# A change to a kernel

A Trainium2 kernel in raw Bass. Each change is traced through the code before it is run; then its result is given, and at the end why.

## The inputs

From the reference program:

~~~python
kernel_name = 'mk_conv_seq_d1_conv_nchw256_r4_849ad8'
_drawn_inputs = setup_inputs
def setup_inputs(seed: int=0):
    np.random.seed(seed)
    _w = jnp.asarray
    def _rec_inputs():
        import jax
        import jax.numpy as jnp
        _gk = jax.random.key(seed)
        x = -0.0003957 + 1 * jax.random.normal(jax.random.fold_in(_gk, 1), (16, 64, 56, 56), jnp.float32)
        return x
    x = _rec_inputs()
    def _L0_conv_setup():
        import jax, jax.numpy as jnp
        import numpy as np
        EPS = 1e-05
        CG_GROUPS = 4
        CG_ALPHA = 2.0
        def conv3x3(x, w, stride=1):
            return jax.lax.conv_general_dilated(x, w, window_strides=(stride, stride), padding=((1, 1), (1, 1)), dimension_numbers=('NCHW', 'OIHW', 'NCHW'))
        def qconv_cg(x, w, theta):
            cin = x.shape[1]
            base = cin // CG_GROUPS
            yp = conv3x3(x[:, :base], w[:, :base])
            yr = conv3x3(x[:, base:], w[:, base:])
            d = jax.nn.sigmoid(CG_ALPHA * (yp - theta[None, :, None, None]))
            return yp + d * yr
        def bn(x, gamma, beta, mean, var):
            inv = gamma * jax.lax.rsqrt(var + EPS)
            return x * inv[None, :, None, None] + (beta - mean * inv)[None, :, None, None]
        key = jax.random.key(seed)
        k0, k1, k2 = jax.random.split(key, 3)
        C = 64
        x = jax.random.normal(k0, (16, C, 56, 56), jnp.float32)
        scale = 1.0 / np.sqrt(C * 9)
        w_a = jax.random.normal(k1, (C, C, 3, 3), jnp.float32) * scale
        w_b = jax.random.normal(k2, (C, C, 3, 3), jnp.float32) * scale
        z = jnp.zeros((C,), jnp.float32)
        o = jnp.ones((C,), jnp.float32)
        return dict(x=x, w_a=w_a, theta_a=z, gamma_a=o, beta_a=z, mean_a=z, var_a=o, w_b=w_b, theta_b=z, gamma_b=o, beta_b=z, mean_b=z, var_b=o)
    _L0_conv_all = _L0_conv_setup()
    _L0_conv_in = {k: v for k, v in _L0_conv_all.items() if k in ('w_a', 'theta_a', 'gamma_a', 'beta_a', 'mean_a', 'var_a', 'w_b', 'theta_b', 'gamma_b', 'beta_b', 'mean_b', 'var_b')}
    del _L0_conv_all
    return {'x': x, 'L0_conv_w_a': _L0_conv_in['w_a'], 'L0_conv_theta_a': _L0_conv_in['theta_a'], 'L0_conv_gamma_a': _L0_conv_in['gamma_a'], 'L0_conv_beta_a': _L0_conv_in['beta_a'], 'L0_conv_mean_a': _L0_conv_in['mean_a'], 'L0_conv_var_a': _L0_conv_in['var_a'], 'L0_conv_w_b': _L0_conv_in['w_b'], 'L0_conv_theta_b': _L0_conv_in['theta_b'], 'L0_conv_gamma_b': _L0_conv_in['gamma_b'], 'L0_conv_beta_b': _L0_conv_in['beta_b'], 'L0_conv_mean_b': _L0_conv_in['mean_b'], 'L0_conv_var_b': _L0_conv_in['var_b']}
def setup_inputs(seed=0):
    import zlib
    import numpy as np
    out = dict(_drawn_inputs(seed))
    spreads = {'L0_conv_theta_a': (0.0, 0.428),
     'L0_conv_gamma_a': (1.0, 0.2),
     'L0_conv_beta_a': (0.0, 0.1),
     'L0_conv_mean_a': (0.0, 0.1),
     'L0_conv_var_a': (1.0, 0.2),
     'L0_conv_theta_b': (0.0, 0.352),
     'L0_conv_gamma_b': (1.0, 0.2),
     'L0_conv_beta_b': (0.0, 0.1),
     'L0_conv_mean_b': (0.0, 0.1),
     'L0_conv_var_b': (1.0, 0.2)}
    factors = {}
    for name, (base, spread) in spreads.items():
        noise = np.random.default_rng([zlib.crc32(name.encode()), seed]).standard_normal(out[name].shape)
        drawn = base * np.exp(spread * noise) if base else spread * noise
        out[name] = jnp.asarray(drawn.astype(out[name].dtype))
    for name, factor in factors.items():
        out[name] = (out[name] * factor).astype(out[name].dtype)
    return out
~~~

## The kernel

This version passes the check below.

~~~python
from contextlib import ExitStack
import concourse.bass as bass
from concourse import mybir
ALU = mybir.AluOpType
ACT = mybir.ActivationFunctionType
F32 = mybir.dt.float32
F32R = mybir.dt.float32r
P = 128
EPS = 1e-5
ALPHA = 2.0
GROUPS = 4
TAPS = 3
RING = 4
BANK = 512
def gated_conv_pair_kernel(nc, x, w_a, theta_a, gamma_a, beta_a, mean_a, var_a,
                           w_b, theta_b, gamma_b, beta_b, mean_b, var_b, out):
    B, C, H, W = x.shape
    assert 2 * C == P and H % 8 == 0
    BASE = C // GROUPS
    MID = 2 * BASE
    SLOTS = H // 2
    HALF = SLOTS // 2
    BLK = HALF // 2
    N = BLK * W
    PADW = W + 2
    assert N <= BANK and 4 * MID == P and 8 * BASE == P
    with ExitStack() as ctx:
        def sb(name, shape, dt=F32):
            return ctx.enter_context(nc.sbuf_tensor(name, shape, dt))
        def sem(name):
            return ctx.enter_context(nc.semaphore(name))
        x_pair = sb("x_pair", [P, RING * SLOTS * W])
        h_pair = sb("h_pair", [P, SLOTS, W])
        win_mid = [sb(f"win_mid{k}", [P, SLOTS, W]) for k in range(2)]
        win_be = [sb(f"win_be{k}", [P, SLOTS, W]) for k in range(2)]
        mid_hi = [sb(f"mid_hi{k}", [P, SLOTS, PADW], F32R) for k in range(2)]
        mid_lo = [sb(f"mid_lo{k}", [P, SLOTS, PADW], F32R) for k in range(2)]
        base_hl = [sb(f"base_hl{k}", [P, SLOTS, PADW], F32R) for k in range(2)]
        last_lh = [sb(f"last_lh{k}", [P, SLOTS, PADW], F32R) for k in range(2)]
        base_hh = [sb(f"base_hh{k}", [P, SLOTS, PADW], F32R) for k in range(2)]
        last_hh = [sb(f"last_hh{k}", [P, SLOTS, PADW], F32R) for k in range(2)]
        gate = sb("gate", [P, 2, 2, N])
        gated = sb("gated", [P, 2, 2, N])
        mixed = sb("mixed", [P, 2, 2, N])
        rows_out = sb("rows_out", [P, HALF, 2, W])
        w_nat = [sb(f"w_nat{k}", [C, C, TAPS, TAPS]) for k in range(2)]
        SECTIONS = ((BASE, MID), (0, BASE), (C - BASE, BASE))
        w_pad = [[sb(f"w_pad{k}_{t}", [C, TAPS, TAPS + 2, n]) for t, (c0, n) in enumerate(SECTIONS)]
                 for k in range(2)]
        w_hi = [[sb(f"w_hi{k}_{t}", [P, TAPS, P], F32R) for t in range(3)] for k in range(2)]
        w_lo = [[sb(f"w_lo{k}_{t}", [P, TAPS, P], F32R) for t in range(3)] for k in range(2)]
        w_two = [[sb(f"w_two{k}_{t}", [P, P], F32R) for t in range(1, 3)] for k in range(2)]
        ident = sb("ident", [C, C])
        prm_rows = sb("prm_rows", [10, P])
        prm = sb("prm", [P, 2, 5])
        veps = sb("veps", [P, 2])
        rvar = sb("rvar", [P, 2])
        rstd0 = sb("rstd0", [P, 2])
        sq = sb("sq", [P, 2])
        corr = sb("corr", [P, 2])
        rstd = sb("rstd", [P, 2])
        inv = sb("inv", [P, 2])
        mi = sb("mi", [P, 2])
        shift = sb("shift", [P, 2])
        gate_bias = sb("gate_bias", [P, 2])
        psum = ctx.enter_context(nc.psum_tensor("acc", [P, 8, BANK], F32))
        w_landed = [sem(f"w_landed{c}") for c in "ab"]
        prm_landed = sem("prm_landed")
        ident_ready = sem("ident_ready")
        wpad_ready = sem("wpad_ready")
        wt_ready = sem("wt_ready")
        whi_ready = sem("whi_ready")
        wlo_ready = sem("wlo_ready")
        prmdup_ready = sem("prmdup_ready")
        prmT_ready = sem("prmT_ready")
        rvar_ready = sem("rvar_ready")
        rstd0_ready = sem("rstd0_ready")
        prm_chain = sem("prm_chain")
        consts_ready = sem("consts_ready")
        edges_zero = sem("edges_zero")
        x_landed = sem("x_landed")
        win_landed = [sem(f"win_landed{c}") for c in "ab"]
        hi_ready = [sem(f"hi_ready{c}") for c in "ab"]
        lo_ready = [sem(f"lo_ready{c}") for c in "ab"]
        hh_landed = [[sem(f"hh_landed{c}{g}") for g in range(2)] for c in "ab"]
        wtwo_ready = sem("wtwo_ready")
        yp_ready = [sem(f"yp_ready{c}") for c in "ab"]
        yr_ready = [sem(f"yr_ready{c}") for c in "ab"]
        gate_ready = [sem(f"gate_ready{c}") for c in "ab"]
        gated_ready = [sem(f"gated_ready{c}") for c in "ab"]
        mixed_ready = [sem(f"mixed_ready{c}") for c in "ab"]
        resid_ready = sem("resid_ready")
        h_ready = sem("h_ready")
        out_ready = sem("out_ready")
        out_stored = [sem(f"out_stored{g}") for g in range(2)]
        def halves(i, g):
            return 2 * i + g + 1
        SPLITS = 4
        def splits(i, g, n=SPLITS):
            return 2 * SPLITS * i + SPLITS * g + n
        WIN_DMAS = 4 + 8
        def windows(i):
            return 16 * WIN_DMAS * (i + 1)
        def x_at(i):
            start = (i % RING) * (SLOTS * W)
            return x_pair[:, bass.ds(start, SLOTS * W)]
        def weight_parts(t):
            U, L = slice(P // 2, P), slice(0, P // 2)
            return ((slice(0, P), slice(0, P)),) if t == 0 else ((L, L), (U, L))
        def half_slots(g):
            return slice(g * HALF, (g + 1) * HALF)
        def banks(g, kind):
            b = 4 * g + 2 * kind
            return psum[:, b:b + 2, 0:N]
        FIRST, LAST = 0, B + 1
        def steps(eng, body):
            body(0)
            body(1)
            with eng.Fori(2, B - 2) as i:
                body(i, True)
            for i in range(B - 2, B + 2):
                body(i)
        def on(i, inner, low, high):
            return inner or low <= i < high
        block = ctx.enter_context(nc.Block())
        @block.sync
        def _(sp):
            x_rows = x.rearrange("b c (s q) w -> b q c s w", q=2)
            out_rows = out.rearrange("b c (g s) w -> b g c (s w)", g=2)
            def load_x(i):
                for q in range(2):
                    dst = x_at(i)[q * C:(q + 1) * C, :].rearrange("c (s w) -> c s w", w=W)
                    src = x_rows[bass.ds(i, 1), q].rearrange("b c s w -> (b c) s w")
                    sp.dma_start(dst, src).then_inc(x_landed, 16)
            def load_windows(src, k):
                parts = [(win_mid[k], 0, MID, BASE), (win_be[k], 0, BASE, 0),
                         (win_be[k], P // 2, BASE, C - BASE)]
                for r in range(4):
                    q = (r + 1) % 2
                    off = (r - 1 - q) // 2
                    lo, hi = max(0, -off), min(SLOTS, SLOTS - off)
                    for dst, p0, n, c0 in parts:
                        sp.dma_start(dst[p0 + r * n:p0 + (r + 1) * n, lo:hi, :]
                                     .rearrange("c s w -> c (s w)"),
                                     src[q * C + c0:q * C + c0 + n,
                                         (lo + off) * W:(hi + off) * W]).then_inc(win_landed[k], 16)
            def store(i, g):
                sp.wait_ge(out_ready, 2 * halves(i, g))
                dst = out_rows[bass.ds(i, 1), g].rearrange("b c n -> (b c) n")
                sp.dma_start(dst, rows_out[g * C:(g + 1) * C].rearrange("c s q w -> c (s q w)")
                             ).then_inc(out_stored[g], 16)
            for k, w in enumerate((w_a, w_b)):
                sp.dma_start(w_nat[k][:].rearrange("o i a b -> o (i a b)"),
                             w.rearrange("o i a b -> o (i a b)")).then_inc(w_landed[k], 16)
                if k == 0:
                    load_x(0)
            h_flat = h_pair[:].rearrange("p s w -> p (s w)")
            sp.wait_ge(edges_zero, 1)
            sp.wait_ge(x_landed, 32)
            load_windows(x_at(0), 0)
            load_x(1)
            def body(i, inner=False):
                if on(i, inner, 0, B - 1):
                    sp.wait_ge(x_landed, 32 * (i + 2))
                    sp.wait_ge(lo_ready[0], splits(i, 1))
                    load_windows(x_at(i + 1), 0)
                if on(i, inner, 2, B + 2):
                    store(i - 2, 1)
                if on(i, inner, 0, B - 2):
                    if on(i, inner, 2, B):
                        sp.wait_ge(resid_ready, halves(i - 2, 1))
                    load_x(i + 2)
                if on(i, inner, 0, B):
                    sp.wait_ge(h_ready, halves(i, 1))
                    if on(i, inner, 1, B):
                        sp.wait_ge(lo_ready[1], splits(i - 1, 1))
                    load_windows(h_flat, 1)
                if on(i, inner, 1, B + 1):
                    store(i - 1, 0)
            steps(sp, body)
            for g in range(2):
                sp.wait_ge(out_stored[g], 16 * B)
        @block.gpsimd
        def _(pool):
            rows = [theta_a, gamma_a, beta_a, mean_a, var_a, theta_b, gamma_b, beta_b, mean_b, var_b]
            for n, v in enumerate(rows):
                pool.dma_start(prm_rows[n:n + 1, 0:C], v.rearrange("(a c) -> a c", a=1)
                               ).then_inc(prm_landed, 16)
            nc.gpsimd.memset(ident[:], 0.0).then_inc(ident_ready, 1)
            pool.wait_ge(ident_ready, 1)
            nc.gpsimd.affine_select(out=ident[:], in_=ident[:], compare_op=ALU.not_equal, fill=1.0,
                                    base=0, pattern=[[-1, C]], channel_multiplier=1
                                    ).then_inc(ident_ready, 1)
            def spread(k, i):
                flat_from = last_lh[k][P // 2:P].rearrange("p s w -> p (s w)").bitcast(F32)
                flat_to = last_hh[k][:].rearrange("p s w -> p (s w)").bitcast(F32)
                for g in range(2):
                    a, z = g * HALF * PADW, (g + 1) * HALF * PADW
                    pool.wait_ge(hi_ready[k], splits(i, g))
                    for half in range(2):
                        pool.dma_start(flat_to[half * (P // 2):(half + 1) * (P // 2), a:z - 1],
                                       flat_from[:, a + half:z - 1 + half]
                                       ).then_inc(hh_landed[k][g], 16)
            spread(0, 0)
            def body(i, inner=False):
                if on(i, inner, 1, B + 1):
                    spread(1, i - 1)
                if on(i, inner, 0, B - 1):
                    spread(0, i + 1)
            steps(pool, body)
        @block.tensor
        def _(pe):
            pe.wait_ge(ident_ready, 2)
            for k in range(2):
                for t, (c0, n) in enumerate(SECTIONS):
                    pe.wait_ge(wpad_ready, 2 * (3 * k + t + 1))
                    for dx in range(TAPS):
                        for q in range(2):
                            last = pe.transpose(
                                psum[0:4 * n, 3 * k + t, (2 * dx + q) * C:(2 * dx + q + 1) * C],
                                w_pad[k][t][:, dx, 1 - q:5 - q, :].rearrange("o r c -> o (r c)"),
                                ident[:])
                    last.then_inc(wt_ready, 1)
            pe.wait_ge(prmdup_ready, 1)
            pe.transpose(psum[:, 6, 0:10], prm_rows[:, :], ident[0:10, 0:10]).then_inc(prmT_ready, 1)
            pe.wait_ge(wtwo_ready, 8)
            pe.wait_ge(rvar_ready, 1)
            def conv(k, i, g):
                taps = range(TAPS)
                mid_h, mid_l, base, last = mid_hi[k], mid_lo[k], base_hl[k], last_lh[k]
                yp = [(base, w_hi[k][1][:, dx], dx) for dx in taps]
                yp += [(base, w_lo[k][1][:, 2], 2), (base_hh[k], w_two[k][0][:], 0)]
                yr = [(mid_h, w_hi[k][0][:, dx], dx) for dx in taps]
                yr += [(mid_h, w_lo[k][0][:, dx], dx) for dx in taps]
                yr += [(mid_l, w_hi[k][0][:, dx], dx) for dx in taps]
                yr += [(last, w_hi[k][2][:, dx], dx) for dx in taps]
                yr += [(last, w_lo[k][2][:, 2], 2), (last_hh[k], w_two[k][1][:], 0)]
                pe.wait_ge(lo_ready[k], splits(i, g))
                for kind, units, done in ((0, yp, yp_ready[k]), (1, yr, yr_ready[k])):
                    for u, (m, w, dx) in enumerate(units):
                        if m is last_hh[k]:
                            pe.wait_ge(hh_landed[k][g], 32 * (i + 1))
                        for b in range(2):
                            s0 = g * HALF + b * BLK
                            mm = pe.matmul(psum[:, 4 * g + 2 * kind + b, 0:N], w,
                                           m[:, s0:s0 + BLK, dx:dx + W],
                                           start=(u == 0), stop=(u == len(units) - 1))
                    mm.then_inc(done, 1)
            def body(i, inner=False):
                for g in range(2):
                    if on(i, inner, 0, B):
                        if on(i, inner, 2, B):
                            pe.wait_ge(mixed_ready[1], halves(i - 2, g))
                        conv(0, i, g)
                for g in range(2):
                    if on(i, inner, 1, B + 1):
                        if on(i, inner, 0, B):
                            pe.wait_ge(mixed_ready[0], halves(i, g))
                        else:
                            pe.wait_ge(mixed_ready[1], halves(i - 2, g))
                        conv(1, i - 1, g)
            steps(pe, body)
        @block.scalar
        def _(act):
            for n in range(6):
                act.wait_ge(wt_ready, n + 1)
                for dst, src in weight_parts(n % 3):
                    nc.scalar.activation(w_hi[n // 3][n % 3][dst].rearrange("p t m -> p (t m)"),
                                         psum[src, n, 0:TAPS * P], ACT.Copy).then_inc(whi_ready, 1)
            act.wait_ge(rvar_ready, 2)
            nc.scalar.activation(rstd0[:], rvar[:], ACT.Sqrt).then_inc(rstd0_ready, 1)
            def split_hi(k, i, g, inner):
                s = half_slots(g)
                if on(i, inner, 1, B):
                    act.wait_ge(yr_ready[k], halves(i - 1, g))
                if g == 0:
                    act.wait_ge(win_landed[k], windows(i))
                for dst, src in ((mid_hi[k][:], win_mid[k][:]),
                                 (base_hl[k][0:P // 2], win_be[k][0:P // 2]),
                                 (base_hh[k][0:P // 2], win_be[k][0:P // 2]),
                                 (last_lh[k][P // 2:P], win_be[k][P // 2:P])):
                    nc.scalar.activation(dst[:, s, 1:1 + W], src[:, s, :], ACT.Copy
                                         ).then_inc(hi_ready[k], 1)
            def open_gate(k, i, g):
                act.wait_ge(yp_ready[k], halves(i, g))
                nc.scalar.activation(gate[:, g], banks(g, 0), ACT.Sigmoid, scale=ALPHA,
                                     bias=gate_bias[:, k:k + 1]).then_inc(gate_ready[k], 1)
            def norm_h(i, g, inner):
                act.wait_ge(mixed_ready[0], halves(i, g))
                if on(i, inner, 1, B):
                    act.wait_ge(win_landed[1], windows(i - 1))
                nc.scalar.activation(h_pair[:, half_slots(g), :].rearrange("p (b s) w -> p b (s w)", b=2),
                                     mixed[:, g], ACT.Relu, scale=inv[:, 0:1],
                                     bias=shift[:, 0:1]).then_inc(h_ready, 1)
            def finish(i, g, inner):
                act.wait_ge(resid_ready, halves(i, g))
                if on(i, inner, 1, B):
                    act.wait_ge(out_stored[g], 16 * i)
                for q in range(2):
                    nc.scalar.activation(
                        rows_out[g * C:(g + 1) * C, :, q, :],
                        gated[q * C:(q + 1) * C, g].rearrange("c b (s w) -> c (b s) w", w=W),
                        ACT.Relu, bias=shift[q * C:(q + 1) * C, 1:2]).then_inc(out_ready, 1)
            act.wait_ge(edges_zero, 1)
            split_hi(0, 0, 0, False)
            split_hi(0, 0, 1, False)
            act.wait_ge(consts_ready, 1)
            def body(i, inner=False):
                if on(i, inner, 0, B):
                    open_gate(0, i, 0)
                if on(i, inner, 2, B + 2):
                    finish(i - 2, 1, inner)
                for g in range(2):
                    if on(i, inner, 1, B + 1):
                        split_hi(1, i - 1, g, inner)
                if on(i, inner, 0, B):
                    norm_h(i, 0, inner)
                    open_gate(0, i, 1)
                    norm_h(i, 1, inner)
                if on(i, inner, 1, B + 1):
                    open_gate(1, i - 1, 0)
                for g in range(2):
                    if on(i, inner, 0, B - 1):
                        split_hi(0, i + 1, g, inner)
                if on(i, inner, 1, B + 1):
                    open_gate(1, i - 1, 1)
                    finish(i - 1, 0, inner)
            steps(act, body)
        @block.vector
        def _(dve):
            for k in range(2):
                for t in (win_mid[k], win_be[k]):
                    for s in (0, SLOTS - 1):
                        nc.vector.memset(t[:, s, :], 0.0)
                for t in (mid_hi[k], mid_lo[k], base_hl[k], last_lh[k], base_hh[k]):
                    last = nc.vector.memset(t[:, :, 0:PADW:PADW - 1].bitcast(F32), 0.0)
            last.then_inc(edges_zero, 1)
            for k in range(2):
                dve.wait_ge(w_landed[k], 16)
                for t, (c0, n) in enumerate(SECTIONS):
                    nc.vector.memset(w_pad[k][t][:, :, 0:5:4, :], 0.0).then_inc(wpad_ready, 1)
                    nc.vector.tensor_copy(w_pad[k][t][:, :, 1:4, :],
                                          w_nat[k][:, c0:c0 + n].rearrange("o i a b -> o b a i")
                                          ).then_inc(wpad_ready, 1)
            dve.wait_ge(prm_landed, 160)
            nc.vector.tensor_copy(prm_rows[:, C:P], prm_rows[:, 0:C]).then_inc(prmdup_ready, 1)
            chain = [0]
            def link(ins):
                chain[0] += 1
                ins.then_inc(prm_chain, 1)
                dve.wait_ge(prm_chain, chain[0])
            dve.wait_ge(prmT_ready, 1)
            nc.vector.tensor_copy(prm[:].rearrange("p k n -> p (k n)"), psum[:, 6, 0:10]
                                  ).then_inc(rvar_ready, 1)
            dve.wait_ge(rvar_ready, 1)
            theta, gamma, beta, mean, var = (prm[:, :, n] for n in range(5))
            link(nc.vector.tensor_scalar(veps[:], var, EPS, None, ALU.add))
            nc.vector.reciprocal(rvar[:], veps[:]).then_inc(rvar_ready, 1)
            made = 0
            for n in range(6):
                made += len(weight_parts(n % 3))
                dve.wait_ge(whi_ready, made)
                for dst, src in weight_parts(n % 3):
                    hi = w_hi[n // 3][n % 3][dst].rearrange("p t m -> p (t m)")
                    nc.vector.tensor_tensor(w_lo[n // 3][n % 3][dst].rearrange("p t m -> p (t m)"),
                                            psum[src, n, 0:TAPS * P], hi.bitcast(F32), ALU.subtract
                                            ).then_inc(wlo_ready, 1)
            dve.wait_ge(wlo_ready, made)
            for k in range(2):
                for t in range(1, 3):
                    for h in range(2):
                        part = slice(h * (P // 2), (h + 1) * (P // 2))
                        nc.vector.tensor_copy(w_two[k][t - 1][part], w_lo[k][t][part, h].bitcast(F32)
                                              ).then_inc(wtwo_ready, 1)
            dve.wait_ge(rstd0_ready, 1)
            link(nc.vector.tensor_tensor(sq[:], rstd0[:], rstd0[:], ALU.mult))
            link(nc.vector.tensor_tensor(corr[:], sq[:], veps[:], ALU.mult))
            link(nc.vector.tensor_scalar(corr[:], corr[:], -0.5, 1.5, ALU.mult, ALU.add))
            link(nc.vector.tensor_tensor(rstd[:], rstd0[:], corr[:], ALU.mult))
            link(nc.vector.tensor_tensor(inv[:], gamma, rstd[:], ALU.mult))
            link(nc.vector.tensor_tensor(mi[:], mean, inv[:], ALU.mult))
            link(nc.vector.tensor_tensor(shift[:], beta, mi[:], ALU.subtract))
            nc.vector.tensor_scalar(gate_bias[:], theta, -ALPHA, None, ALU.mult
                                    ).then_inc(consts_ready, 1)
            def split_lo(k, i, g):
                s = half_slots(g)
                mid, be = win_mid[k], win_be[k]
                U, L = slice(P // 2, P), slice(0, P // 2)
                for n, (dst, src, hi) in ((1, (mid_lo[k][:], mid[:], mid_hi[k][:])),
                                          (2, (base_hl[k][U], be[L], base_hl[k][L])),
                                          (4, (last_lh[k][L], be[U], last_lh[k][U]))):
                    dve.wait_ge(hi_ready[k], splits(i, g, n))
                    nc.vector.tensor_tensor(dst[:, s, 1:1 + W], src[:, s, :],
                                            hi[:, s, 1:1 + W].bitcast(F32), ALU.subtract
                                            ).then_inc(lo_ready[k], 1)
                nc.vector.tensor_copy(base_hh[k][U, s, 0:W], be[L, s, :]).then_inc(lo_ready[k], 1)
            def mix(k, i, g, inner):
                dve.wait_ge(gate_ready[k], halves(i, g))
                dve.wait_ge(yr_ready[k], halves(i, g))
                if k == 0:
                    if on(i, inner, 2, B):
                        dve.wait_ge(out_ready, 2 * halves(i - 2, g))
                else:
                    if on(i, False, B - 1, B) and not inner:
                        dve.wait_ge(out_ready, 2 * halves(i - 1, g))
                nc.vector.tensor_tensor(gated[:, g], gate[:, g], banks(g, 1), ALU.mult
                                        ).then_inc(gated_ready[k], 1)
                dve.wait_ge(gated_ready[k], halves(i, g))
                if k == 1:
                    dve.wait_ge(h_ready, halves(i + 1, g) if (inner or i + 1 < B) else 2 * B)
                nc.vector.tensor_tensor(mixed[:, g], gated[:, g], banks(g, 0), ALU.add
                                        ).then_inc(mixed_ready[k], 1)
                if k == 1:
                    dve.wait_ge(mixed_ready[1], halves(i, g))
                    xs = x_at(i).rearrange("p (g b n) -> p g b n", g=2, b=2)[:, g]
                    nc.vector.scalar_tensor_tensor(gated[:, g], mixed[:, g], inv[:, 1:2], xs,
                                                   ALU.mult, ALU.add).then_inc(resid_ready, 1)
            dve.wait_ge(edges_zero, 1)
            for g in range(2):
                split_lo(0, 0, g)
            def body(i, inner=False):
                if on(i, inner, 2, B + 2):
                    mix(1, i - 2, 1, inner)
                for g in range(2):
                    if on(i, inner, 1, B + 1):
                        split_lo(1, i - 1, g)
                for g in range(2):
                    if on(i, inner, 0, B):
                        mix(0, i, g, inner)
                for g in range(2):
                    if on(i, inner, 0, B - 1):
                        split_lo(0, i + 1, g)
                if on(i, inner, 1, B + 1):
                    mix(1, i - 1, 0, inner)
            steps(dve, body)
_PARAMS = [f"L0_conv_{n}_{c}" for c in "ab" for n in ("w", "theta", "gamma", "beta", "mean", "var")]
_INS = ["x"] + _PARAMS
def kernel(**inputs):
    import numpy as _np
    import concourse.bacc as _bacc
    from concourse import mybir as _mybir
    from concourse.bass_utils import run_bass_kernel_spmd as _run
    nc = _bacc.Bacc("TRN2", target_bir_lowering=False, num_devices=1)
    arrays, args = {}, []
    for name in _INS:
        a = _np.ascontiguousarray(inputs[name])
        arrays[f"in_{name}_dram"] = a
        args.append(nc.dram_tensor(f"in_{name}_dram", a.shape, _mybir.dt.from_np(a.dtype), kind="ExternalInput").ap())
    shape = inputs["x"].shape
    args.append(nc.dram_tensor("out_0_dram", shape, _mybir.dt.from_np(_np.dtype("float32")), kind="ExternalOutput").ap())
    gated_conv_pair_kernel(nc, *args)
    r = _run(nc, [arrays], core_ids=[0])
    return r.results[0]["out_0_dram"]
~~~

## The check

Each version is built for the chip and then run in the instruction-level simulator with its race detector on. The run must end, and the outputs must be finite and agree with the reference within bounds. A version can fail by a data race, a semaphore race, a deadlock, NaN or inf, wrong values, a read of memory that it has not written, or a refusal by the build. The simulator fills memory that was never written with NaN and refuses most reads of bytes that still belong to an earlier tile. The race detector takes semaphore waits and drains, with what follows from them, as order. Queue order serves between TensorE's matmuls and transposes, except in the row-tile case below; on another engine it does not order a compute instruction's write after an earlier compute instruction's read, whatever the distance. It also counts as data races, when nothing orders them, two engines on one PSUM bank and 32-partition quadrant, reads included; two matmuls from different row tiles of one tiling mode into one bank and quadrant; and two Pool instructions in which different Q7 cores both read or both write the same 16 partitions, the cores being counted from each operand's start partition. A wait on an engine's compute instruction covers its earlier compute instructions. Most reads of SBUF or PSUM bytes last written under another tensor's name are refused, padding included.

## Change 1, to the kernel above

~~~diff
--- before.py
+++ after.py
@@ -79,7 +79,8 @@
         consts_ready = sem("consts_ready")
         edges_zero = sem("edges_zero")
         x_landed = sem("x_landed")
-        win_landed = [sem(f"win_landed{c}") for c in "ab"]
+        mid_landed = [sem(f"mid_landed{c}") for c in "ab"]
+        be_landed = [sem(f"be_landed{c}") for c in "ab"]
         hi_ready = [sem(f"hi_ready{c}") for c in "ab"]
         lo_ready = [sem(f"lo_ready{c}") for c in "ab"]
         hh_landed = [[sem(f"hh_landed{c}{g}") for g in range(2)] for c in "ab"]
@@ -98,9 +99,8 @@
         SPLITS = 4
         def splits(i, g, n=SPLITS):
             return 2 * SPLITS * i + SPLITS * g + n
-        WIN_DMAS = 4 + 8
-        def windows(i):
-            return 16 * WIN_DMAS * (i + 1)
+        def windows(i, dmas):
+            return 16 * dmas * (i + 1)
         def x_at(i):
             start = (i % RING) * (SLOTS * W)
             return x_pair[:, bass.ds(start, SLOTS * W)]
@@ -133,17 +133,17 @@
                     src = x_rows[bass.ds(i, 1), q].rearrange("b c s w -> (b c) s w")
                     sp.dma_start(dst, src).then_inc(x_landed, 16)
             def load_windows(src, k):
-                parts = [(win_mid[k], 0, MID, BASE), (win_be[k], 0, BASE, 0),
-                         (win_be[k], P // 2, BASE, C - BASE)]
-                for r in range(4):
-                    q = (r + 1) % 2
-                    off = (r - 1 - q) // 2
-                    lo, hi = max(0, -off), min(SLOTS, SLOTS - off)
-                    for dst, p0, n, c0 in parts:
+                for dst, p0, n, c0, landed in ((win_mid[k], 0, MID, BASE, mid_landed[k]),
+                                               (win_be[k], 0, BASE, 0, be_landed[k]),
+                                               (win_be[k], P // 2, BASE, C - BASE, be_landed[k])):
+                    for r in range(4):
+                        q = (r + 1) % 2
+                        off = (r - 1 - q) // 2
+                        lo, hi = max(0, -off), min(SLOTS, SLOTS - off)
                         sp.dma_start(dst[p0 + r * n:p0 + (r + 1) * n, lo:hi, :]
                                      .rearrange("c s w -> c (s w)"),
                                      src[q * C + c0:q * C + c0 + n,
-                                         (lo + off) * W:(hi + off) * W]).then_inc(win_landed[k], 16)
+                                         (lo + off) * W:(hi + off) * W]).then_inc(landed, 16)
             def store(i, g):
                 sp.wait_ge(out_ready, 2 * halves(i, g))
                 dst = out_rows[bass.ds(i, 1), g].rearrange("b c n -> (b c) n")
@@ -162,6 +162,7 @@
             def body(i, inner=False):
                 if on(i, inner, 0, B - 1):
                     sp.wait_ge(x_landed, 32 * (i + 2))
+                    sp.wait_ge(hi_ready[0], splits(i, 1))
                     sp.wait_ge(lo_ready[0], splits(i, 1))
                     load_windows(x_at(i + 1), 0)
                 if on(i, inner, 2, B + 2):
@@ -173,6 +174,7 @@
                 if on(i, inner, 0, B):
                     sp.wait_ge(h_ready, halves(i, 1))
                     if on(i, inner, 1, B):
+                        sp.wait_ge(hi_ready[1], splits(i - 1, 1))
                         sp.wait_ge(lo_ready[1], splits(i - 1, 1))
                     load_windows(h_flat, 1)
                 if on(i, inner, 1, B + 1):
@@ -196,7 +198,8 @@
                 flat_to = last_hh[k][:].rearrange("p s w -> p (s w)").bitcast(F32)
                 for g in range(2):
                     a, z = g * HALF * PADW, (g + 1) * HALF * PADW
-                    pool.wait_ge(hi_ready[k], splits(i, g))
+                    pool.wait_ge(edges_zero, 1)
+                    pool.wait_ge(hi_ready[k], splits(i, g, 3))
                     for half in range(2):
                         pool.dma_start(flat_to[half * (P // 2):(half + 1) * (P // 2), a:z - 1],
                                        flat_from[:, a + half:z - 1 + half]
@@ -235,6 +238,7 @@
                 yr += [(mid_l, w_hi[k][0][:, dx], dx) for dx in taps]
                 yr += [(last, w_hi[k][2][:, dx], dx) for dx in taps]
                 yr += [(last, w_lo[k][2][:, 2], 2), (last_hh[k], w_two[k][1][:], 0)]
+                pe.wait_ge(hi_ready[k], splits(i, g))
                 pe.wait_ge(lo_ready[k], splits(i, g))
                 for kind, units, done in ((0, yp, yp_ready[k]), (1, yr, yr_ready[k])):
                     for u, (m, w, dx) in enumerate(units):
@@ -269,16 +273,18 @@
                                          psum[src, n, 0:TAPS * P], ACT.Copy).then_inc(whi_ready, 1)
             act.wait_ge(rvar_ready, 2)
             nc.scalar.activation(rstd0[:], rvar[:], ACT.Sqrt).then_inc(rstd0_ready, 1)
-            def split_hi(k, i, g, inner):
+            def split_hi(k, i, g, inner, parts=range(SPLITS)):
                 s = half_slots(g)
-                if on(i, inner, 1, B):
+                U, L = slice(P // 2, P), slice(0, P // 2)
+                if 0 in parts and on(i, inner, 1, B):
                     act.wait_ge(yr_ready[k], halves(i - 1, g))
-                if g == 0:
-                    act.wait_ge(win_landed[k], windows(i))
-                for dst, src in ((mid_hi[k][:], win_mid[k][:]),
-                                 (base_hl[k][0:P // 2], win_be[k][0:P // 2]),
-                                 (base_hh[k][0:P // 2], win_be[k][0:P // 2]),
-                                 (last_lh[k][P // 2:P], win_be[k][P // 2:P])):
+                for n in parts:
+                    if g == 0 and n == 0:
+                        act.wait_ge(mid_landed[k], windows(i, 4))
+                    if g == 0 and n == 1:
+                        act.wait_ge(be_landed[k], windows(i, 8))
+                    dst, src = ((mid_hi[k][:], win_mid[k][:]), (base_hl[k][L], win_be[k][L]),
+                                (last_lh[k][U], win_be[k][U]), (base_hh[k][L], win_be[k][L]))[n]
                     nc.scalar.activation(dst[:, s, 1:1 + W], src[:, s, :], ACT.Copy
                                          ).then_inc(hi_ready[k], 1)
             def open_gate(k, i, g):
@@ -288,7 +294,8 @@
             def norm_h(i, g, inner):
                 act.wait_ge(mixed_ready[0], halves(i, g))
                 if on(i, inner, 1, B):
-                    act.wait_ge(win_landed[1], windows(i - 1))
+                    act.wait_ge(mid_landed[1], windows(i - 1, 4))
+                    act.wait_ge(be_landed[1], windows(i - 1, 8))
                 nc.scalar.activation(h_pair[:, half_slots(g), :].rearrange("p (b s) w -> p b (s w)", b=2),
                                      mixed[:, g], ACT.Relu, scale=inv[:, 0:1],
                                      bias=shift[:, 0:1]).then_inc(h_ready, 1)
@@ -306,25 +313,30 @@
             split_hi(0, 0, 1, False)
             act.wait_ge(consts_ready, 1)
             def body(i, inner=False):
-                if on(i, inner, 0, B):
-                    open_gate(0, i, 0)
-                if on(i, inner, 2, B + 2):
-                    finish(i - 2, 1, inner)
+                a, b, after = on(i, inner, 0, B), on(i, inner, 1, B + 1), on(i, inner, 0, B - 1)
+                before = on(i, inner, 2, B + 2)
                 for g in range(2):
-                    if on(i, inner, 1, B + 1):
-                        split_hi(1, i - 1, g, inner)
-                if on(i, inner, 0, B):
-                    norm_h(i, 0, inner)
-                    open_gate(0, i, 1)
-                    norm_h(i, 1, inner)
-                if on(i, inner, 1, B + 1):
-                    open_gate(1, i - 1, 0)
+                    if b:
+                        split_hi(1, i - 1, g, inner, range(3))
+                    if a:
+                        open_gate(0, i, g)
+                    if g == 0 and before:
+                        finish(i - 2, 1, inner)
+                    if g == 1 and a:
+                        norm_h(i, 0, inner)
+                    if b:
+                        split_hi(1, i - 1, g, inner, [3])
                 for g in range(2):
-                    if on(i, inner, 0, B - 1):
-                        split_hi(0, i + 1, g, inner)
-                if on(i, inner, 1, B + 1):
-                    open_gate(1, i - 1, 1)
-                    finish(i - 1, 0, inner)
+                    if after:
+                        split_hi(0, i + 1, g, inner, range(3))
+                    if b:
+                        open_gate(1, i - 1, g)
+                    if g == 0 and a:
+                        norm_h(i, 1, inner)
+                    if g == 1 and b:
+                        finish(i - 1, 0, inner)
+                    if after:
+                        split_hi(0, i + 1, g, inner, [3])
             steps(act, body)
         @block.vector
         def _(dve):
@@ -388,7 +400,7 @@
                 U, L = slice(P // 2, P), slice(0, P // 2)
                 for n, (dst, src, hi) in ((1, (mid_lo[k][:], mid[:], mid_hi[k][:])),
                                           (2, (base_hl[k][U], be[L], base_hl[k][L])),
-                                          (4, (last_lh[k][L], be[U], last_lh[k][U]))):
+                                          (3, (last_lh[k][L], be[U], last_lh[k][U]))):
                     dve.wait_ge(hi_ready[k], splits(i, g, n))
                     nc.vector.tensor_tensor(dst[:, s, 1:1 + W], src[:, s, :],
                                             hi[:, s, 1:1 + W].bitcast(F32), ALU.subtract
@@ -419,19 +431,23 @@
             for g in range(2):
                 split_lo(0, 0, g)
             def body(i, inner=False):
+                a, b, after = on(i, inner, 0, B), on(i, inner, 1, B + 1), on(i, inner, 0, B - 1)
                 if on(i, inner, 2, B + 2):
                     mix(1, i - 2, 1, inner)
-                for g in range(2):
-                    if on(i, inner, 1, B + 1):
-                        split_lo(1, i - 1, g)
-                for g in range(2):
-                    if on(i, inner, 0, B):
-                        mix(0, i, g, inner)
-                for g in range(2):
-                    if on(i, inner, 0, B - 1):
-                        split_lo(0, i + 1, g)
-                if on(i, inner, 1, B + 1):
+                if b:
+                    split_lo(1, i - 1, 0)
+                if a:
+                    mix(0, i, 0, inner)
+                if b:
+                    split_lo(1, i - 1, 1)
+                if a:
+                    mix(0, i, 1, inner)
+                if after:
+                    split_lo(0, i + 1, 0)
+                if b:
                     mix(1, i - 1, 0, inner)
+                if after:
+                    split_lo(0, i + 1, 1)
             steps(dve, body)
 _PARAMS = [f"L0_conv_{n}_{c}" for c in "ab" for n in ("w", "theta", "gamma", "beta", "mean", "var")]
 _INS = ["x"] + _PARAMS
~~~

### Trace

1. The hunks in order.
 - Semaphores: `win_landed` becomes `mid_landed` and `be_landed`.
 - `windows(i, dmas)` returns 16·dmas·(i+1).
 - `load_windows`: the loop is turned inside out, 4 DMAs on mid and 8 on be.
 - SP: adds `hi_ready` waits before each window reload.
 - Pool `spread`: waits `edges_zero` and third-part `hi_ready`.
 - PE `conv`: adds a full `hi_ready` wait.
 - ACT `split_hi`: takes `parts`; last_lh is now third and base_hh fourth.
 - `norm_h`: waits both window semaphores.
 - ACT body: reordered around the split parts.
 - DVE `split_lo`: count 4 becomes 3. DVE body: interleaved.

2. Counts of the new window semaphores. Four `r` trips on `win_mid` give 4·16 = 64 per image, and two tuples of four on `win_be` give 128. `windows(0, 4)` = 64, `windows(0, 8)` = 128, and for i=15 they give 1024 and 2048. Could a later image's DMA fill an earlier wait? Reloads for i+1 follow `sp.wait_ge(hi_ready[k], splits(i, 1))`, which ACT raises only after its window waits for i. For k=1, `norm_h(i, ·)` also waits on windows(i-1), and the next increments follow `h_ready` halves(i,1), raised after those waits. Each wait has one possible set of increments.

3. Overwriting windows. Readers are ACT's four copies and DVE's three subtractions and one copy. `hi_ready` no longer follows from `lo_ready`, since DVE stops at count 3 while base_hh's copy is count 4. The added SP wait `splits(i, 1)` = 8i+8 covers that fourth copy for both halves, and the `lo_ready` wait covers DVE. So the gap opened by the reorder is closed by the added line.

4. Does every part read landed data? Part 0 with g=0 waits mid, part 1 with g=0 waits be; parts 2, 3 and all of g=1 come later on the same queue after those waits. DVE: n=1 reads win_mid after part 0; n=2 reads win_be and base_hl after count 2; n=3 reads last_lh[U], which is now exactly part 2 (count 3). The final base_hh[U] copy reads be[L] after that wait. The edges come from `edges_zero`, awaited by ACT and DVE.

5. `spread` reads last_lh[U] with its edge columns. Count `splits(i, g, 3)` = 8i+4g+3 follows the last_lh copy; for i=0, g=0 it is 3, and the increments on `hi_ready[k]` come as 3, 4, 7, 8, because g=0 part 3 is issued before g=1 part 0 in both loops. The edge columns are memset on DVE and the new `edges_zero` wait covers them. Can last_lh or last_hh be overwritten early? part 0 of image i+1 waits `yr_ready[k]` halves(i,g), and PE waited `hh_landed` before that yr. This also keeps `hh_landed` from getting the next image's 32 before its wait passes. Closed.

6. PE operands. conv reads base_hh[L], part 3, covered by the new `hi_ready` full wait; DVE operands are covered by `lo_ready`. Overwrites: `if 0 in parts` places the yr wait ahead of part 0; part 3 is behind it on ACT. DVE writes of mid_lo, base_hl[U], last_lh[L], base_hh[U] follow hi counts 1 to 3 of the same image, so yr is inherited.

7. PSUM on the first trips. PE body 1 runs `conv(0, 1, g)` without a mixed wait. Might it write banks that `mix(0,0,g)` is reading? DVE body 0 is now mix(0,0,0), mix(0,0,1), split_lo(0,1,0), split_lo(0,1,1). `lo_ready[0]` splits(1,0) is raised behind both mixes, and a wait covers earlier instructions on that engine. The mixes in turn waited `gate_ready`, so ACT's reads are over. Later, conv(0,i,g) waits `mixed_ready[1]` halves(i-2,g), and conv(1,i-1,g) waits `mixed_ready[0]` halves(i,g), or the i-2 form at body 16.

8. Shared gate, gated, mixed.
 - gate: open_gate follows yp, which follows PE's mixed wait, which follows DVE's read.
 - gated: mix(0,i,g) waits `out_ready` 2·halves(i-2,g); mix(1,i-1,g) is after mix(0,i,g) through yr and PE's mixed wait; image 15 has its own out_ready wait.
 - mixed: mix(1,i-1,g) waits `h_ready` halves(i,g). For mix(0,1,0) there is no `h_ready` wait: does norm_h(0,0) finish reading first? split_lo(1,0,0) still precedes mix(0,1,0), and its `hi_ready[1]` increments are behind norm_h(0,1) on ACT. Holds for g=1 too. Mix(0,i) against norm_h(i-1) later is covered by the `h_ready` waits in mix(1,i-2).

9. Cycle check, middle body i.
 - ACT: hi(1,i-1,0) three parts, gate(0,i,0), finish(i-2,1), part 3, hi(1,i-1,1) three parts, gate(0,i,1), norm_h(i,0), part 3, hi(0,i+1,0) three parts, gate(1,i-1,0), norm_h(i,1), part 3, hi(0,i+1,1), gate(1,i-1,1), finish(i-1,0), part 3.
 - DVE: mix(1,i-2,1), lo(1,i-1,0), mix(0,i,0), lo(1,i-1,1), mix(0,i,1), lo(0,i+1,0), mix(1,i-1,0), lo(0,i+1,1).
 - gate(0,i,0) needs conv(0,i,0), whose hi and lo came in body i-1. Part 3 of hi(1,i-1,0) waits behind finish(i-2,1), which needs only mix(1,i-2,1), first on DVE. norm_h(i,0) needs mix(0,i,0), whose waits are already met by gate(0,i,0) and finish(i-2,0).

10. The tighter links. gate(1,i-1,0) precedes norm_h(i,1): conv(1,i-1,0) needs hi and lo of (1,i-1,0), `mixed_ready[0]` (i,0), and `spread(1,i-1)` g=0, all issued earlier. norm_h(i,1) needs mix(0,i,1), which needs gate(0,i,1) and finish(i-2,1), both earlier. mix(1,i-1,0) needs h_ready (i,0), earlier on ACT. gate(1,i-1,1) needs conv(1,i-1,1), whose lo precedes mix(0,i,1). SP's first load in body i needs hi(0,i,1) part 3 from the end of body i-1; hi(0,i+1,0) then gets its windows. SP's `hi_ready[1]` splits(i-1,1) is raised before norm_h(i,1). Pool's spread(0,i+1) follows spread(1,i-1), both fed in that order.

11. Ends. Body 0 has `b` false: gate, norm_h and hi(0,1) run alone. Body 15 has `after` false. Body 16 gives hi(1,15), finish(14,1), gate(1,15,·), finish(15,0); DVE gives mix(1,14,1), both splits, mix(1,15,0). Body 17 leaves mix(1,15,1) and finish(15,1). Each part is issued once, so the counts reach 128 per hi semaphore.

12. Other operands: ACT and DVE slices keep their partitions and start quadrants, so no operand is new in kind; two names more stay below the 256 on the core, of which some are reserved. Final weighing: the riskiest new access is ACT's late base_hh copy, closed for PE by `pe.wait_ge(hi_ready[k], splits(i, g))` and for the window reload by SP's added wait. No open fault remains; the forecast is a pass.

Verdict before the run: it passes the check (chance of passing: 90 in 100).

### Result

The version passed the check.

## Why change 1 passed

A near version failed with a data race:

~~~text
RaceCondition: Single-core race (core 0)
WRITE(win_be0) without proper synchronization with prior op READ(win_be0) which is Activation instruction #19, but this WRITE is only synchronized with Activation instructions through #18. The current op is SDMA packets on HWDGE queue of SP (qSPDynamicHW) engines 0,1,2,3,4,5,6,7,8,9,10,11,12,13,14,15 (#22 on engine 0).
Prior Instruction I-1411 : ACT Activation out=[dt.float32r@base_hh0_set+813:[[1624, 64], [58, 14], [1, 56]]] in=[dt.float32@win_be0_set+784:[[1568, 64], [1, 784]], 0, 1, 0] func=ActivationFunctionType.Copy  update:S[hi_readya]++1
[cut]
~~~

From that version to this one:

~~~diff
--- before.py
+++ after.py
@@ -163,4 +163,5 @@
                 if on(i, inner, 0, B - 1):
                     sp.wait_ge(x_landed, 32 * (i + 2))
+                    sp.wait_ge(hi_ready[0], splits(i, 1))
                     sp.wait_ge(lo_ready[0], splits(i, 1))
                     load_windows(x_at(i + 1), 0)
@@ -174,4 +175,5 @@
                     sp.wait_ge(h_ready, halves(i, 1))
                     if on(i, inner, 1, B):
+                        sp.wait_ge(hi_ready[1], splits(i - 1, 1))
                         sp.wait_ge(lo_ready[1], splits(i - 1, 1))
                     load_windows(h_flat, 1)
@@ -197,4 +199,5 @@
                 for g in range(2):
                     a, z = g * HALF * PADW, (g + 1) * HALF * PADW
+                    pool.wait_ge(edges_zero, 1)
                     pool.wait_ge(hi_ready[k], splits(i, g, 3))
                     for half in range(2):
~~~

The place most easily broken is the reload of `win_be`. The change issues the `base_hh` copy as part 3, the fourth `hi_ready` increment of each half, while `split_lo` now waits only for counts 1, 2 and 3. So `lo_ready` no longer implies that ACT has finished reading `win_be`. In the kernel before the change, DVE's wait for count 4 gave that order.

`sp.wait_ge(hi_ready[0], splits(i, 1))`, which is 8 for image 0, covers the fourth copy of both halves before `load_windows(x_at(i + 1), 0)`. The `hi_ready[1]` wait names the same copy for the other convolution, where SP's `h_ready` wait already gives the order: `norm_h(i, 1)` comes after that copy on ACT.

The near version lacks these waits, and its message names the pair. Counting ACT's instructions gives ten weight copies, one Sqrt, then eight copies of image 0. #18 is the `last_lh` copy of half 1 and #19 is its `base_hh` copy, whose output offset 813 is 14·58 + 1. The DMA's write to `win_be0` was ordered only through #18. The deciding rule comes from the check and the message: a wait on an engine's compute instruction covers its earlier compute instructions, not the next one. In the near version `win_be1` was not exposed, because SP's wait on `h_ready` at halves(i, 1) already covers that copy.

On a chip. No chip run of this version is shown, and a pass in the simulator leaves that open.

The trace in hindsight. The forecast was right, and step 3 decided it by naming the count 3 gap and the SP wait that closes it.

Step 8 is false in "open_gate follows yp, which follows PE's mixed wait": `conv(0, 1, g)` has no mixed wait, since that begins at i = 2. There the order comes from `lo_ready[0]`, as step 7 found.

Step 9 is false in "already met by gate(0,i,0) and finish(i-2,0)": `mix(0, i, 0)` also waits `yr_ready[0]` at halves(i, 0), which PE raises after `yp_ready` and after `hh_landed`. No cycle follows, because `spread(0, i)` was fed in the previous body. Step 9 is also false in "which needs only mix(1,i-2,1)": `finish(i-2, 1)` also waits `out_stored[1]` for image i-3, whose store SP issues in body i-1, so no cycle follows there either.

The pass settles, for the checker, the cycle tracing of steps 9 to 11 and the reuse of `gated` and `mixed`.

To carry over. When a change reorders an engine's copies and lowers a consumer's wait count, check whether a DMA that reloads the source had inherited its order from the old count, and look for a direct wait on the copy now issued last.
